# A change to a kernel

A Trainium2 kernel in raw Bass. Each change is traced through the code before it is run; then its result is given, and at the end why.

## The inputs

From the reference program:

~~~python
kernel_name = 'mk_seq_postln_d1_jaxref_r8_668b85'
~~~

The reference program's inputs, by name, type and shape:

~~~text
L0_attn_x: float32 [1, 2048, 128]
L0_attn_q_proj_weight: float32 [128, 128]
L0_attn_k_proj_weight: float32 [128, 128]
L0_attn_v_proj_weight: float32 [128, 128]
L0_attn_o_proj_weight: float32 [128, 128]
L0_ffn_ln1_w: float32 [128]
L0_ffn_ln1_b: float32 [128]
L0_ffn_w_qkv: float32 [128, 384]
L0_ffn_w_proj: float32 [128, 128]
L0_ffn_ln2_w: float32 [128]
L0_ffn_ln2_b: float32 [128]
L0_ffn_gate_w: float32 [128, 8]
L0_ffn_gate_b: float32 [8]
L0_ffn_w1: float32 [8, 128, 512]
L0_ffn_w2: float32 [8, 512, 128]
~~~

## The kernel

This version passes the check below. Parts that the changes do not touch are left out, as marked.

~~~python
from contextlib import ExitStack
import numpy as np
import concourse.bass as bass
from concourse import mybir
ALU = mybir.AluOpType
ACT = mybir.ActivationFunctionType
AX = mybir.AxisListType
F32 = mybir.dt.float32
BF16 = mybir.dt.bfloat16
U32 = mybir.dt.uint32
I32 = mybir.dt.int32
S = 2048
D = 128
H = 16
DK = D // H
E = 8
HID = 4 * D
EPS = 1e-5
THETA = 10000.0
P = 128
NP = 3
ROWS = NP * NP * DK
SHIFT_ROW = 96
KR = SHIFT_ROW + 1
BLK = 512
NB = S // BLK
TB = BLK // P
G = 4
HG = H // G
SCALE = float(1.0 / np.sqrt(DK))
VW = DK + 1
NSUB = 64
RING = 4
UNDER = 64.0 / SCALE
SPAN = 124.0 / SCALE
WSLOTS = 3
PSLOTS = 4
SIDE_FIRST, SIDE_LAST = 19, 31
PADW = 4096
TURN_STEP = 3
UNROLLED = 2
def steps_of(causal, qb):
    return TB * (qb + 1) if causal else S // P
def first_step(causal, qb):
    return sum(G * steps_of(causal, b) for b in range(qb))
def ring_steps(causal, qb):
    return sum(1 + (G - UNROLLED) * steps_of(causal, b) for b in range(qb))
def pre_step(c):
    n, steps = 2 * TB * E, SIDE_LAST + 1 - SIDE_FIRST
    return next(k for k in range(steps) if n * (k + 1) // steps >= (c + 1) * E) + SIDE_FIRST - S // P
def build(nc, xT_d, x_d, wa_d, wo_d, wqkv_d, wproj_d, ln1w_d, ln1b_d, ln2w_d, ln2b_d, gw_d, gb_d,
          w1_d, w2_d, cos_d, sin_d, ident_d, blk_d, cmask_d, iota_d, pad_d, out_d):
    ctx = ExitStack()
    with ctx:
        def sb(name, shape, dt=F32):
            return ctx.enter_context(nc.sbuf_tensor(name, shape, dt))
        def sem(name):
            return ctx.enter_context(nc.semaphore(name))
        KA = sb("key_rows", [P, H * S], BF16)
        QA = sb("query_rows", [P, 2 * H * BLK], BF16)
        parts = sb("parts", [P, 4 * NP * BLK], BF16)
        q3 = parts[:, 0:2 * NP * BLK].rearrange("p (s j t) -> p s j t", s=2, j=NP)
        k3 = parts[:, 2 * NP * BLK:].rearrange("p (s j t) -> p s j t", s=2, j=NP)
        wring = parts[:, :].bitcast(F32).rearrange("p (s e n) -> p s e n", s=WSLOTS, e=E)
        V = sb("values", [P, (S // P) * H * VW])
        vring = sb("values_ring", [P, RING, HG, VW])
        Pr = sb("probs", [P, 2, HG, BLK])
        xn = sb("x_rows", [P, S // P, D])
        early = sb("early_late", [P, 3 * S])
# ... lines 70 to 87 left out
        tg = sqk[:, 0:4 * BLK].bitcast(F32).rearrange("p (n t) -> p n t", n=2)
        zb = sb("z_rows", [P, TB, D])
        att = sb("attn_rows", [P, TB, D])
        hT = sb("h_cols", [P, BLK])
        yb = wa[:, 0:TB * D].rearrange("p (i d) -> p i d", i=TB)
        ident = sb("ident", [P, P])
        blkf = sb("blk_f", [P, H])
        blk = sb("blk", [P, H], BF16)
        cmask = sb("cmask", [P, P])
        masked = sb("masked", [P, P])
        ln = sb("ln_wb", [P, 4])
        gw = sb("gate_w", [P, E])
        gb = sb("gate_b", [P, E])
        iota = sb("iota", [P, E])
        rec = sb("recip", [P, 2, TB, 2])
        mnat = sb("row_max", [P, TB, H])
        mpart = sb("row_max_parts", [P, 2])
        nq = sb("q_norms", [P, S // P, H])
        low = sb("row_low", [P, S // P, H])
        bound = sb("row_bound", [P, S // P, H])
        shf = sb("row_shift", [P, S // P, H])
        sw = Pr[:, :, :, :].rearrange("p s h t -> p (s h t)")[:, 0:3 * S // P * H].rearrange(
            "p (n k h) -> p n k h", n=3, k=S // P)
        kmx = sb("k_norm_max", [H, 2])
        kdg = sb("k_norm_diag", [H, H])
        kmb = sb("k_norm_rows", [P, H])
        oks = sb("row_ok", [P, 2])
        negc = sb("neg_shift", [H, S], BF16)
        negf = sb("neg_shift_final", [H, BLK], BF16)
        onesf = sb("ones_f", [P, P])
        flags = sb("flags", [1, 2], I32)
        st = sb("ln_stats", [P, TB, 6])
        mv = sb("ln_meanvar", [P, TB, 2])
        nw = sb("ln_newton", [P, 4, TB])
        lg = sb("logits", [P, TB, E])
        mx8 = sb("logit_max", [P, TB, 8])
        ix8 = sb("logit_at", [P, TB, 8], U32)
        ixf = sb("logit_at_f", [P, TB])
        oh = sb("onehot", [P, TB, E])
        ohT = sb("onehot_T", [E, BLK], BF16)
        esel = sb("expert_rows", [E, E * P], BF16)
        k_scratch = nc.dram_tensor("k_scratch", (2, NP, DK, H, S), BF16, kind="Internal").ap()
        q_scratch = nc.dram_tensor("q_scratch", (2, NP, DK, H, S), BF16, kind="Internal").ap()
        ps = ctx.enter_context(nc.psum_tensor("ps", [P, 8, BLK], F32))
        def sums_bank(g):
            return ps[:, 4 + g % 2, :]
        ps6, ps7 = ps[:, 6, :], ps[:, 7, :]
        ps7r = ps7.rearrange("p (i d) -> p i d", i=TB)
        ld_a, ld_w, ld_x, ld_e, ld_pad = (sem(n) for n in ("ld_a", "ld_w", "ld_x", "ld_e", "ld_pad"))
        ld_b = [sem(f"ld_b{b}") for b in range(NB)]
        ld_m = [sem(f"ld_m{n}") for n in range(WSLOTS)]
        init, scratch_out = sem("init"), sem("scratch_out")
        dch, pch = sem("dve_chain"), sem("pool_chain")
        A = {}
        for a in (1, 2):
            s = {}
            for n in ("q_proj", "k_proj", "v_proj", "q_taken", "k_taken", "v_taken", "q_split", "k_split",
                      "sq_q", "sq_k", "nk_mm", "nk_max", "kdiag", "kmb_mm", "nq_mm", "nq_taken",
                      "shift", "shiftT", "negc", "ok", "ok_mm", "flag", "final",
                      "S", "exp", "pv", "v", "evac", "recip", "pt", "norm", "post_t", "post_e", "post_p",
                      "post_x"):
# ... lines 149 to 161 left out
        m_mk, m_ms, m_pd, m_pp, m_mm, m_xh, m_arg, m_tanh, m_hid, m_yT, m_yn, m_out, m_done = (
            sem(f"m_{n}") for n in ("mask_mm", "mask", "prod_dve", "prod_pool", "mm", "pre_copied",
                                    "tanh_arg", "tanh", "hid", "yT", "yn", "out", "done"))
        KAv = KA[:, :].rearrange("p (h t) -> p h t", h=H)
# ... lines 166 to 191 left out
            def to_scratch(p3, scratch, b):
                sp.dma_start(scratch[:, :, :, b * BLK:(b + 1) * BLK].rearrange("j d h t -> (d h) j t"), p3
                             ).then_inc(scratch_out, 16)
                parts_out[0] += 16
            def scratch_written():
                sp.wait_ge(scratch_out, parts_out[0])
            def key_rows(a, heads, t0, t1, done):
                src = k_scratch[a - 1].rearrange("j d h t -> (j d) h t")
                for i in range(NP):
                    for j in range(NP):
                        r = (i * NP + j) * DK
                        sp.dma_start(KAv[r:r + DK, heads, t0:t1], src[i * DK:(i + 1) * DK, heads, t0:t1]
                                     ).then_inc(done, 16)
            def query_rows(a, b):
                src = q_scratch[a - 1, :, :, :, b * BLK:(b + 1) * BLK].rearrange("j d h t -> (j d) h t")
                for i in range(NP):
                    r = i * NP * DK
                    sp.dma_start(QAv[r:r + NP * DK, b % 2, :, :], src).then_inc(A[a]["q_rows"][b % 2], 16)
            def shift_row(a, b):
                sp.wait_ge(A[a]["final"], b + 1)
                sp.dma_start(QAv[SHIFT_ROW:SHIFT_ROW + 1, b % 2, :, :], negf[:, :]).then_inc(A[a]["c_row"], 16)
            def slot_free(a, b):
                if b >= 2:
                    sp.wait_ge(A[a]["S"], 2 * first_step(a == 1, b - 1))
                elif a == 2:
                    sp.wait_ge(A[1]["S"], 2 * first_step(True, NB - 1 + b))
# ... lines 218 to 251 left out
            def expert_weights(n):
                b, c = n // (2 * TB), n % (2 * TB)
                if n >= WSLOTS:
                    sp.wait_ge(m_mm, (n - WSLOTS + 1) * E)
                u = slice(c % TB * P, (c % TB + 1) * P)
                src = w1_d[:, :, u] if c < TB else w2_d[:, u, :]
                sp.dma_start(wring[:, n % WSLOTS], src.rearrange("e p n -> p e n")).then_inc(ld_m[n % WSLOTS], 16)
            def rows_out(b):
                sp.wait_ge(m_out, b + 1)
                sp.dma_start(out_d[b * BLK:(b + 1) * BLK, :].rearrange("(i p) d -> p i d", p=P), zb[:, :, :]
                             ).then_inc(m_done, 16)
# ... lines 263 to 278 left out
        def _(pe):
            def mm(out, l, r, start=True, stop=True):
                return nc.tensor.matmul(out, l, r, start=start, stop=stop, skip_group_check=True)
            def turned(out, rows, m=P):
                for i in range(TB):
                    last = nc.tensor.transpose(out[0:m, i * P:(i + 1) * P], rows(i), ident[:, :])
                return last
            def project1(b):
                s = A[1]
                pe.wait_ge(ld_b[b], 48)
                src = xT[:, b * BLK:(b + 1) * BLK]
                for n in range(4):
                    name = "q" if n < 2 else "k"
                    pe.wait_ge(s[name + "_taken"], b)
                    mm(ps[:, n, :], wa[:, n * D:(n + 1) * D], src).then_inc(s[name + "_proj"], 1)
                pe.wait_ge(s["v_taken"], b)
                for i in range(TB):
                    last = mm(ps[:, 4, i * D:(i + 1) * D], src[:, i * P:(i + 1) * P], wa[:, 4 * D:5 * D])
                last.then_inc(s["v_proj"], 1)
            def project2(b):
                s = A[2]
                pe.wait_ge(hTs, b + 1)
                mm(ps6, wqkv[:, 0:D], hT[:, :]).then_inc(s["q_proj"], 1)
                mm(ps7, wqkv[:, D:2 * D], hT[:, :]).then_inc(s["k_proj"], 1)
            def project2_values(b):
                s = A[2]
                pe.wait_ge(s["q_taken"], b + 1)
                for i in range(TB):
                    last = mm(ps[:, 6, i * D:(i + 1) * D], hT[:, i * P:(i + 1) * P], wqkv[:, 2 * D:3 * D])
                last.then_inc(s["v_proj"], 1)
            def key_norms(a, b):
                s = A[a]
                if a == 1 and b == 0:
                    pe.wait_ge(init, 2)
                pe.wait_ge(s["sq_k"], b + 1)
                if a == 1:
                    pe.wait_ge(s["nk_max"], b)
                mm(ps[0:H, 7, :], blk[:, :], sq[:, 1, :]).then_inc(s["nk_mm"], 1)
            def key_bound(a):
                s = A[a]
                pe.wait_ge(s["kdiag"], 1)
                mm(ps[:, 7, 0:H], onesf[0:H, :], kdg[:, :]).then_inc(s["kmb_mm"], 1)
            def query_norms(a, b):
                s = A[a]
                pe.wait_ge(s["sq_q"], b + 1)
                pe.wait_ge(s["v_taken" if a == 2 else "nq_taken"], b + (a == 2))
                for n in range(2 if a == 1 else 1):
                    for i in range(TB):
                        at = (n * TB + i) * H
                        last = mm(ps[:, 6, at:at + H], sq[:, 2 * n, i * P:(i + 1) * P], blk[:, :])
                last.then_inc(s["nq_mm"], 1)
            def lows(b, i):
                t = b * TB + i
                if t == 0:
                    pe.wait_ge(kbd, 1)
                pe.wait_ge(A[2]["nq_taken"], b + 1)
                pe.wait_ge(low_taken, t)
                for c in range(H * NSUB // BLK):
                    last = mm(ps[:, 6 + c, :], q3[:, b % 2, 0, i * P:(i + 1) * P], kblk[:, c * BLK:(c + 1) * BLK])
                last.then_inc(low_mm, 1)
            def settle(a):
                s = A[a]
                key_bound(a)
                pe.wait_ge(s["shift"], 1)
                for b in range(NB):
                    if b:
                        pe.wait_ge(s["negc"], b)
                    turned(ps7, lambda i: shf[:, b * TB + i, :], H).then_inc(s["shiftT"], 1)
                pe.wait_ge(s["ok"], 1)
                mm(ps[0:1, 6, 0:1], oks[:, 1:2], onesf[:, 0:1]).then_inc(s["ok_mm"], 1)
            def keys_there(a, qb):
                if a == 1 and qb == 0:
                    pe.wait_ge(ld_pad, 16 * (H * S + 2 * H * BLK) // 2 // PADW)
                if a == 1:
                    pe.wait_ge(A[1]["k_rows"][qb % 2], 16 * NP * NP * (qb // 2 + 1))
                elif qb == 0:
                    pe.wait_ge(k_early, 16 * NP * NP * G)
                    pe.wait_ge(A[2]["k_rows"][0], 16 * NP * NP)
            def general(a, qb, base):
                s = A[a]
                f = a - 1
                pe.wait_ge(s["flag"], 1)
                bad = pe.value_load(flags[0:1, f:f + 1], min_val=0, max_val=P)
                with pe.If(bad != 0):
                    keys_there(a, qb)
                    pe.wait_ge(s["q_rows"][qb % 2], 16 * NP * (qb // 2 + 1))
                    pe.wait_ge(s["exp"], 2 * base + 2)
                    with pe.Fori(0, H) as h:
                        for i in range(TB):
                            nk = qb * BLK + (i + 1) * P if a == 1 else S
                            pe.wait_ge(s["gen_f"][qb], h * TB + i + 1)
                            for c in range(0, nk, BLK):
                                n = min(BLK, nk - c)
                                last = mm(ps[:, c // BLK, 0:n],
                                          QA[0:ROWS, bass.ds(h * BLK + (qb % 2) * H * BLK + i * P, P)],
                                          KA[0:ROWS, bass.ds(h * S + c, n)])
                            last.then_inc(s["gen_s"][qb], 1)
                    pe.wait_ge(s["gen_f"][qb], H * TB + 1)
                    turned(ps7, lambda i: mnat[:, i, :], H).then_inc(s["gen_s"][qb], 1)
                    pe.wait_ge(s["gen_d"][qb], 2 * H * TB + 1 if a == 1 else 1)
            def scores(s, slot, g, kt_at, t, lo, p):
                pe.wait_ge(s["exp"], 2 * t + p + 1)
                for hh in range(2):
                    h = g * HG + 2 * p + hh
                    last = mm(ps[:, 2 * p + hh, lo:BLK], KA[0:KR, bass.ds(h * S + kt_at, P)],
                              QA[0:KR, bass.ds(h * BLK + slot * H * BLK + lo, BLK - lo)])
                last.then_inc(s["S"], 1)
            def values(a, step, n, p):
                s = A[a]
                t, i, lo = step["t"], step["i"], step["lo"] // P
                if step["ring"] is not None and p == 0:
                    pe.wait_ge(s["v"], step["ring"])
                pe.wait_ge(s["exp"], 2 * t + p + 3)
                if step["cut"] is not None:
                    pe.wait_ge(s["dg"], step["cut"] + p)
                if step["start"] and p == 0 and n >= 2:
                    pe.wait_ge(s["norm"], n - 1)
                out = step["bank"]
                for odd in range(2):
                    first = max(0, (lo - odd + 1) // 2)
                    if first > 1:
                        continue
                    for hh in range(2):
                        h = 2 * p + hh
                        at = 32 * (2 * odd + hh)
                        w = vring[:, i, h, :] if step["ring"] is not None else Vv[:, step["kt"], step["g"] * HG + h, :]
                        src = Pr[:, i % 2, h, :].rearrange("k (j o q) -> k j o q", o=2, q=P)[:, first:, odd, :]
                        last = mm(out[at:at + VW, 2 * p * P + first * P:2 * (p + 1) * P], w, src,
                                  start=step["start"] and p == 0, stop=step["stop"])
                last.then_inc(s["pv"], 1)
            def turn(a, n, bank):
                s = A[a]
                pe.wait_ge(s["evac"], n + 1)
                turned(bank, lambda i: accs[:, i * P:(i + 1) * P]).then_inc(s["pt"], 1)
            def post_turn(a, qb):
                s = A[a]
                pe.wait_ge(s["norm"], G * (qb + 1))
                turned(ps6, lambda i: att[:, i, :]).then_inc(s["post_t"], 1)
            def post_project(a, qb):
                s = A[a]
                pe.wait_ge(s["post_e"], qb + 1)
                for i in range(TB):
                    last = mm(ps[:, 7, i * D:(i + 1) * D], attT[:, i * P:(i + 1) * P], (wo if a == 1 else wproj)[:, :])
                last.then_inc(s["post_p"], 1)
            def z_turn(b):
                pe.wait_ge(z, b + 1)
                turned(ps6, lambda i: zb[:, i, :]).then_inc(zT, 1)
            def m_turn(b):
                pe.wait_ge(m_z, b + 1)
                turned(ps6, lambda i: zb[:, i, :]).then_inc(m_zT, 1)
            def m_gate(b):
                pe.wait_ge(m_h, b + 1)
                for i in range(TB):
                    last = mm(ps[:, 7, i * E:(i + 1) * E], hT[:, i * P:(i + 1) * P], gw[:, :])
                last.then_inc(m_g, 1)
            def m_onehot(b):
                pe.wait_ge(m_oh, b + 1)
                turned(ps7, lambda i: oh[:, i, :], E).then_inc(m_ohT, 1)
            def m_masks(b, e0, e1):
                pe.wait_ge(m_ohTs, b + 1)
                for e in range(e0, e1):
                    pe.wait_ge(m_ms, b * E + max(0, e - 1))
                    mm(ps[:, 6 + e % 2, :], esel[:, e * P:(e + 1) * P], ohT[:, :]).then_inc(m_mk, 1)
            def m_products(b, k0, k1):
                for k in range(k0, k1):
# ... lines 444 to 457 left out
                    else:
                        out, start, stop = ps6, k == TB * E, k == 2 * TB * E - 1
                    mm(out, wring[:, (n // E) % WSLOTS, e, :], prod[:, n % PSLOTS, :], start, stop).then_inc(m_mm, 1)
            def m_back(b):
                pe.wait_ge(m_yT, b + 1)
                turned(ps7, lambda i: yT[:, i * P:(i + 1) * P]).then_inc(m_yn, 1)
            def group(a, qb, g, n, pending, side):
                s = A[a]
                causal = a == 1
                T = steps_of(causal, qb)
                t0 = first_step(causal, qb) + g * T
                full = qb if causal else NB
                looped = g >= UNROLLED
                ring0 = ring_steps(causal, qb) + 1 + (g - UNROLLED) * T if looped else None
                g_last = not looped and g == UNROLLED - 1
                def step(kb, i, diag, opening):
                    nonlocal pending
                    lo = i * P if diag else 0
                    at = kb * TB + i
                    for p in range(2):
                        scores(s, qb % 2, g, kb * BLK + i * P, t0 + at, lo, p)
                        if pending is not None:
                            values(a, pending, n, p)
                    pending = dict(t=t0 + at, i=i, lo=lo, g=g, bank=sums_bank(g), kt=at, ring=ring0 + at + 1 if looped else None,
                                   cut=2 * (n * TB + i) + 1 if diag else None, start=opening and i == 0, stop=False)
                    if opening and i == TURN_STEP and n:
                        turn(a, n - 1, sums_bank(g - 1))
                    for f in side.get(at, ()) if isinstance(kb, int) else ():
                        f()
                def steps(kb, diag, opening):
                    for i in range(TB):
                        step(kb, i, diag, opening)
                steps(0, full == 0, True)
                if full > 1:
                    if looped:
                        t_in, r_in = t0 + TB - 1, ring0 + TB
                        with pe.Fori(1, full) as kb:
                            pending = dict(pending, t=t_in + (kb - 1) * TB, ring=r_in + (kb - 1) * TB)
                            steps(kb, False, False)
                        pending = dict(pending, t=t0 + full * TB - 1, ring=ring0 + full * TB)
                    else:
                        for kb in range(1, full):
                            steps(kb, False, False)
                if causal and full > 0:
                    steps(full, True, False)
                return dict(pending, stop=True, **({"ring": ring_steps(causal, qb) + 1} if g_last else {}))
            def attention(a, side):
                causal = a == 1
                s = A[a]
                general(a, 0, 0)
                pending = None
                for qb in range(NB):
                    base, T = first_step(causal, qb), steps_of(causal, qb)
                    keys_there(a, qb)
                    if not causal and qb == 0:
                        pe.wait_ge(v_moved, 1)
                    pe.wait_ge(s["q_rows"][qb % 2], 16 * NP * (qb // 2 + 1))
                    pe.wait_ge(s["c_row"], 16 * (qb + 1))
                    todo = side(qb)
                    for g in range(G):
                        here = {p - g * T: f for p, f in todo.items() if g * T <= p < (g + 1) * T}
                        if g == 1 and qb + 1 < NB:
                            general(a, qb + 1, base + T)
                        pending = group(a, qb, g, G * qb + g, pending, here)
                for p in range(2):
                    values(a, pending, 0, p)
                turn(a, G * NB - 1, sums_bank(G - 1))
            def side1(qb):
                if qb == 0:
                    return {}
                b = qb - 1
                todo = {5: [lambda: post_turn(1, b)], 7: [lambda: post_project(1, b)], 14: [lambda: z_turn(b)],
                        16: [lambda: project2(b)], 18: [lambda: project2_values(b)],
                        20: [lambda: key_norms(2, b), lambda: query_norms(2, b)]}
                for i in range(TB):
                    todo[21 + i] = [lambda i=i: lows(b, i)]
                return todo
            def side2(qb):
                if qb == 0:
                    return {}
                b = qb - 1
                todo = {5: [lambda: post_turn(2, b)], 7: [lambda: post_project(2, b)], 10: [lambda: m_turn(b)],
                        11: [lambda: m_gate(b)], 13: [lambda: m_onehot(b)]}
                for e in range(0, E, 2):
                    todo[14 + e // 2] = [lambda e=e: m_masks(b, e, e + 2)]
                first, last, n = SIDE_FIRST, SIDE_LAST, 2 * TB * E
                cuts = [n * k // (last + 1 - first) for k in range(last + 2 - first)]
                for k in range(last + 1 - first):
                    todo.setdefault(first + k, []).append(lambda k=k: m_products(b, cuts[k], cuts[k + 1]))
                todo[33] = [lambda: m_back(b)]
                return todo
            pe.wait_ge(ld_a, 16)
            for b in range(NB + 1):
                if b < NB:
                    project1(b)
                if b:
                    key_norms(1, b - 1)
                    query_norms(1, b - 1)
            settle(1)
            attention(1, side1)
            b = NB - 1
# ... lines 559 to 579 left out
        def _(act):
            def exps(a, t, i, lo):
                s = A[a]
                for p in range(2):
                    act.wait_ge(s["pv"], 2 * t + p + 5)
                    act.wait_ge(s["S"], 2 * t + p + 1)
                    nc.scalar.activation(Pr[:, i % 2, 2 * p:2 * p + 2, lo:BLK], ps[:, 2 * p:2 * p + 2, lo:BLK],
                                         ACT.Exp, scale=SCALE).then_inc(s["exp"], 1)
            def group(a, qb, g, side):
                causal = a == 1
                full = qb if causal else NB
                t0 = first_step(causal, qb) + g * steps_of(causal, qb)
                def steps(kb, diag):
                    for i in range(TB):
                        exps(a, t0 + kb * TB + i, i, i * P if diag else 0)
                        if isinstance(kb, int):
                            for f in side.get(kb * TB + i, ()):
                                f()
                if full and isinstance(g, int) and side:
                    for kb in range(full):
                        steps(kb, False)
                elif full:
                    with act.Fori(0, full) as kb:
                        steps(kb, False)
                if causal:
                    steps(full, True)
            def pre_copy(b, c):
                act.wait_ge(m_mm, b * 2 * TB * E + (c + 1) * E)
                if c == 0 and b:
                    pass
                nc.scalar.activation(hid[:, c, :], ps[:, 6 + c % 2, :], ACT.Copy).then_inc(m_xh, 1)
            def tanh(b, c):
                act.wait_ge(m_arg, b * TB + c + 1)
                nc.scalar.activation(tg[:, c % 2, :], tg[:, c % 2, :], ACT.Tanh,
                                     scale=float(np.sqrt(2.0 / np.pi))).then_inc(m_tanh, 1)
# ... lines 615 to 644 left out
        def _(pool):
            chain = [0]
            def link(ins):
                chain[0] += 1
                ins.then_inc(pch, 1)
                pool.wait_ge(pch, chain[0])
# ... lines 651 to 665 left out
            def cut(t, i):
                s = A[1]
                for p in range(2):
                    pool.wait_ge(s["exp"], 2 * t + p + 3)
                    pool.sem_inc(dg_seen, 1)
                    at = Pr[:, i % 2, 2 * p:2 * p + 2, i * P:(i + 1) * P]
                    nc.gpsimd.affine_select(out=at, in_=at, compare_op=ALU.is_ge, fill=0.0, base=0,
                                            pattern=[[0, 2], [1, P]], channel_multiplier=-1).then_inc(s["dg"], 1)
            def group(a, qb, g, ring):
                s = A[a]
                causal = a == 1
                full = qb if causal else NB
                t0 = first_step(causal, qb) + g * steps_of(causal, qb)
                def copy_in(kb, i):
                    t = t0 + kb * TB + i
                    pool.wait_ge(s["pv"], 2 * t + 2)
                    nc.gpsimd.tensor_copy(
                        vring[:, i, :, :],
                        V[:, bass.ds((kb * TB + i) * H * VW + g * HG * VW, HG * VW)].rearrange(
                            "p (h w) -> p h w", h=HG)).then_inc(s["v"], 1)
                def steps(kb, diag):
                    for i in range(TB):
                        if ring:
                            copy_in(kb, i)
                        if diag:
                            cut(t0 + kb * TB + i, i)
                if full and ring:
                    with pool.Fori(0, full) as kb:
                        steps(kb, False)
                if causal:
                    steps(full, True)
                if not ring and g == UNROLLED - 1:
                    copy_in(steps_of(causal, qb) // TB - 1, TB - 1)
# ... lines 699 to 712 left out
            link(nc.gpsimd.memset(V[:, :], 1.0))
            nc.gpsimd.memset(oks[:, :], 0.0).then_inc(init, 1)
            for a in (1, 2):
                pool.sem_inc(A[a]["pv"], 2 * RING)
# ... lines 717 to 737 left out
        def _(dve):
            chain = [0]
            def link(ins):
                chain[0] += 1
                ins.then_inc(dch, 1)
                dve.wait_ge(dch, chain[0])
            tt, ts, copy = nc.vector.tensor_tensor, nc.vector.tensor_scalar, nc.vector.tensor_copy
            def mark(ins, s, n):
                ins.then_inc(s, 1)
                dve.wait_ge(s, n)
            def rsqrt(y, v, h, t, turns):
                link(ts(y.bitcast(I32), v.bitcast(I32), -0.5, 1597463007.0, ALU.mult, ALU.add))
                link(ts(h, v, -0.5, None, ALU.mult))
                for _ in range(turns):
                    link(tt(t, y, y, ALU.mult))
                    link(tt(t, t, h, ALU.mult))
                    link(nc.vector.scalar_tensor_tensor(out=y, in0=t, scalar=1.5, in1=y, op0=ALU.add, op1=ALU.mult))
            def layernorm(dst, src):
# ... lines 756 to 761 left out
                v, y, h, t = (nw[:, n, :] for n in range(4))
                link(ts(v, mv[:, :, 1], EPS, None, ALU.add))
                rsqrt(y, v, h, t, 3)
                for i in range(TB):
                    ins = ts(dst[:, i, :], src[:, i, :], mv[:, i, 0:1], nw[:, 1, i:i + 1], ALU.subtract, ALU.mult)
                return ins
            def cut_in_parts(work, p3, square):
                link(copy(p3[:, 0, :], work))
                link(tt(square, work, work, ALU.mult))
                link(tt(work, work, p3[:, 0, :], ALU.subtract))
                link(copy(p3[:, 1, :], work))
                return tt(p3[:, 2, :], work, p3[:, 1, :], ALU.subtract)
            def split1(b):
                s = A[1]
                c = slice(b * BLK, (b + 1) * BLK)
                dve.wait_ge(ld_b[b], 48)
                dve.wait_ge(s["k_proj"], 2 * b + 2)
# ... lines 779 to 783 left out
                tt(qa[:, :], ps[:, 0, :], cos[:, c], ALU.mult)
                mark(tt(qr[:, :], ps[:, 1, :], sin[:, c], ALU.mult), s["q_taken"], b + 1)
                if b >= 2:
                    dve.wait_ge(s["k_rows"][b % 2], 16 * NP * NP * (b // 2))
# ... lines 788 to 792 left out
                tt(sq[:, 2, :], q3[:, b % 2, 0, :], k3[:, b % 2, 0, :], ALU.mult).then_inc(s["sq_q"], 1)
            def take_key_norms(a, b):
                s = A[a]
                dve.wait_ge(s["nk_mm"], b + 1)
                mark(nc.vector.tensor_reduce(kmx[:, (b > 0):(b > 0) + 1], ps[0:H, 7, :], AX.X, ALU.max),
                     s["nk_max"], b + 1)
                if b:
                    link(tt(kmx[:, 0:1], kmx[:, 0:1], kmx[:, 1:2], ALU.max))
            def spread_key_norms(a):
                s = A[a]
                ts(kdg[:, :], ident[0:H, 0:H], kmx[:, 0:1], 1.03, ALU.mult, ALU.mult).then_inc(s["kdiag"], 1)
                dve.wait_ge(s["kmb_mm"], 1)
                link(copy(kmb[:, :], ps[:, 7, 0:H]))
            def take_query_norms(a, b):
                s = A[a]
                tiles = slice(b * TB, (b + 1) * TB)
                v = ps[:, 6, 0:2 * TB * H].rearrange("p (n i h) -> p n i h", n=2, i=TB)
                dve.wait_ge(s["nq_mm"], b + 1)
                if a == 1:
                    copy(low[:, tiles, :], v[:, 1])
                mark(copy(nq[:, tiles, :], v[:, 0]), s["nq_taken"], b + 1)
            def shift(a):
                s = A[a]
                q2, lo, u, c = nq[:, :, :], low[:, :, :], bound[:, :, :], shf[:, :, :]
                w = [sw[:, k] for k in range(3)]
                km = kmb[:, :].unsqueeze(1).to_broadcast([P, S // P, H])
                link(tt(u, q2, km, ALU.mult))
                link(ts(u, u, 1e-20, None, ALU.add))
                rsqrt(w[0], u, w[1], w[2], 2)
                link(tt(u, u, w[0], ALU.mult))
                mark(nc.vector.scalar_tensor_tensor(out=c, in0=u, scalar=-UNDER, in1=lo, op0=ALU.add, op1=ALU.max),
                     s["shift"], 1)
                link(tt(u, u, lo, ALU.subtract))
                link(nc.vector.scalar_tensor_tensor(out=u, in0=q2, scalar=1e-10, in1=u, op0=ALU.mult, op1=ALU.max))
                link(nc.vector.scalar_tensor_tensor(out=u, in0=km, scalar=1e-10, in1=u, op0=ALU.mult, op1=ALU.max))
                link(ts(u, u, SPAN, None, ALU.is_le))
                link(nc.vector.tensor_reduce(oks[:, 0:1], u, AX.XY, ALU.min))
                ts(oks[:, 1:2], oks[:, 0:1], -1.0, 1.0, ALU.mult, ALU.add).then_inc(s["ok"], 1)
            def take_shift(a, b):
                s = A[a]
                dve.wait_ge(s["shiftT"], b + 1)
                mark(ts(negc[:, b * BLK:(b + 1) * BLK], ps[0:H, 7, :], -1.0, None, ALU.mult), s["negc"], b + 1)
            def take_ok(a):
                s = A[a]
                dve.wait_ge(s["ok_mm"], 1)
                mark(copy(flags[0:1, a - 1:a], ps[0:1, 6, 0:1]), s["flag"], 1)
            def settle(a):
                spread_key_norms(a)
                shift(a)
                for b in range(NB):
                    take_shift(a, b)
                take_ok(a)
            def general(a, qb):
                s = A[a]
                f = a - 1
                if qb:
                    dve.wait_ge(s["c_row"], 16 * qb)
                elif a == 2:
                    dve.wait_ge(A[1]["c_row"], 16 * NB)
                bad = dve.value_load(flags[0:1, f:f + 1], min_val=0, max_val=P)
                with dve.If(bad != 0):
                    dve.sem_inc(s["gen_f"][qb], 1)
                    with dve.Fori(0, H) as h:
                        for i in range(TB):
                            dve.wait_ge(s["gen_s"][qb], h * TB + i + 1)
                            to = mnat[:, i, bass.ds(h, 1)]
                            if a == 1:
                                at, seen = i * P, (h * TB + i) * 2
                                tt(masked[:, :], ps[:, qb, at:at + P], cmask[:, :], ALU.add)
                                flat = ps[:, :, :].rearrange("p b t -> p (b t)")
                                n = qb * BLK + at
                                if n:
                                    ins = nc.vector.tensor_reduce(mpart[:, 0:1], flat[:, 0:n], AX.X, ALU.max)
                                else:
                                    ins = nc.vector.memset(mpart[:, 0:1], -3e38)
                                mark(ins, s["gen_d"][qb], seen + 1)
                                mark(nc.vector.tensor_reduce(mpart[:, 1:2], masked[:, :], AX.X, ALU.max),
                                     s["gen_d"][qb], seen + 2)
                                tt(to, mpart[:, 0:1], mpart[:, 1:2], ALU.max).then_inc(s["gen_f"][qb], 1)
                            else:
                                nc.vector.tensor_reduce(to, ps[:, 0:4, :], AX.XY, ALU.max).then_inc(s["gen_f"][qb], 1)
                    dve.wait_ge(s["gen_s"][qb], H * TB + 1)
                    mark(ts(negc[:, qb * BLK:(qb + 1) * BLK], ps[0:H, 7, :], -1.0, None, ALU.mult),
                         s["gen_d"][qb], 2 * H * TB + 1 if a == 1 else 1)
                copy(negf[:, :], negc[:, qb * BLK:(qb + 1) * BLK]).then_inc(s["final"], 1)
            def evac(a, done, g):
                s = A[a]
                dve.wait_ge(s["pv"], 2 * (RING + done))
                copy(accs[:, :], sums_bank(g)).then_inc(s["evac"], 1)
            def norm(a, n, g):
                s = A[a]
                dve.wait_ge(s["pt"], n + 1)
                v = sums_bank(g).rearrange("q (p i h c) -> q p i h c", p=2, i=TB, h=2)
                mark(nc.vector.reciprocal(rec[:, :, :, :], v[:, :, :, :, DK]), s["recip"], n + 1)
                for p in range(2):
                    o = att[:, :, (g * HG + 2 * p) * DK:(g * HG + 2 * p + 2) * DK].rearrange("q i (h d) -> q i h d", h=2)
                    ins = tt(o, v[:, p, :, :, 0:DK], rec[:, p].unsqueeze(3).to_broadcast([P, TB, 2, DK]), ALU.mult)
                ins.then_inc(s["norm"], 1)
            def post(a, qb):
                s = A[a]
                dve.wait_ge(s["post_t"], qb + 1)
                copy(attT[:, :], ps6).then_inc(s["post_e"], 1)
                dve.wait_ge(s["post_p"], qb + 1)
                xb = xn[:, qb * TB:(qb + 1) * TB, :]
                if a == 1 and qb == 0:
                    dve.wait_ge(ld_x, 16)
                mark(tt(xb if a == 1 else yb[:, :, :], xb, ps7r, ALU.add), s["post_x"], qb + 1)
            def rows_to_h(b, due):
                xb = xn[:, b * TB:(b + 1) * TB, :]
                link(layernorm(xb, xb))
                due(11)
                layernorm(zb, xb).then_inc(z, 1)
            def split2(b, due):
                s = A[2]
                due(14)
                dve.wait_ge(zT, b + 1)
                ts(hT[:, :], ps6, ln[:, 0:1], ln[:, 1:2], ALU.mult, ALU.add).then_inc(hTs, 1)
                due(16)
                dve.wait_ge(s["q_proj"], b + 1)
# ... lines 912 to 928 left out
                if b == 0:
                    tt(kblk[:, :].rearrange("p (h t) -> p h t", h=H),
                       k3[:, 0, 0, 0:NSUB].unsqueeze(1).to_broadcast([P, H, NSUB]),
                       blk[:, :].unsqueeze(2).to_broadcast([P, H, NSUB]), ALU.mult).then_inc(kbd, 1)
                due(20)
                for work, p3, done in ((ka, k3, "k_split"), (qa, q3, "q_split")):
# ... lines 935 to 945 left out
            def route(b):
                xb = xn[:, b * TB:(b + 1) * TB, :]
                if b:
                    dve.wait_ge(m_done, 16 * b)
                layernorm(zb, yb).then_inc(m_z, 1)
                dve.wait_ge(m_zT, b + 1)
                ts(hT[:, :], ps6, ln[:, 2:3], ln[:, 3:4], ALU.mult, ALU.add).then_inc(m_h, 1)
                link(tt(xb, xb, yb[:, :, :], ALU.add))
                dve.wait_ge(m_g, b + 1)
# ... lines 955 to 966 left out
                dve.wait_ge(m_ohT, b + 1)
                copy(ohT[:, :], ps[0:E, 7, :]).then_inc(m_ohTs, 1)
            def masks(b, e0, e1):
                for e in range(e0, e1):
                    dve.wait_ge(m_mk, b * E + e + 1)
                    mark(copy(ms[:, e, :], ps[:, 6 + e % 2, :]), m_ms, b * E + e + 1)
            def products(b, c):
                for k in range(c * E, (c + 1) * E, 2):
                    n = b * 2 * TB * E + k
                    if n >= PSLOTS:
                        dve.wait_ge(m_mm, n - PSLOTS + 1)
                    tt(prod[:, n % PSLOTS, :], hT[:, :] if c < TB else hid[:, c - TB, :], ms[:, k % E, :], ALU.mult
                       ).then_inc(m_pd, 1)
            def gelu_arg(b, c):
                dve.wait_ge(m_xh, b * TB + c + 1)
                x, t = hid[:, c, :], tg[:, c % 2, :]
                link(tt(t, x, x, ALU.mult))
                link(ts(t, t, 0.044715, 1.0, ALU.mult, ALU.add))
                tt(t, t, x, ALU.mult).then_inc(m_arg, 1)
            def gelu(b, c):
                dve.wait_ge(m_tanh, b * TB + c + 1)
                x, t = hid[:, c, :], tg[:, c % 2, :]
                mark(nc.vector.scalar_tensor_tensor(out=x, in0=t, scalar=1.0, in1=x, op0=ALU.add, op1=ALU.mult),
                     m_hid, b * TB + c + 1)
            def experts(b, due):
                products(b, 0)
                due(19)
                products(b, 1)
                gelu_arg(b, 0)
                products(b, 2)
                gelu(b, 0)
                gelu_arg(b, 1)
                products(b, 3)
                gelu(b, 1)
                gelu_arg(b, 2)
                products(b, TB)
                gelu(b, 2)
                gelu_arg(b, 3)
                products(b, TB + 1)
                gelu(b, 3)
                products(b, TB + 2)
                products(b, TB + 3)
                dve.wait_ge(m_mm, (b + 1) * 2 * TB * E)
                due(32)
                ts(yT[:, :], ps6, 0.5, None, ALU.mult).then_inc(m_yT, 1)
            def finish(b):
                xb = xn[:, b * TB:(b + 1) * TB, :]
                dve.wait_ge(m_yn, b + 1)
                link(tt(xb, xb, ps7r, ALU.add))
                layernorm(zb, xb).then_inc(m_out, 1)
            def attention(a):
                causal = a == 1
                general(a, 0)
                for qb in range(NB):
                    base, T = first_step(causal, qb), steps_of(causal, qb)
                    at = [0]
                    def due(step):
                        while at[0] < 2 * G:
                            g, what = divmod(at[0], 2)
                            if step < (g + 1) * T + (TURN_STEP if what else 0):
                                return
                            if what == 0:
                                if g == 0 and qb + 1 < NB:
                                    general(a, qb + 1)
                                evac(a, base + (g + 1) * T, g)
                            elif g < G - 1:
                                norm(a, G * qb + g, g)
                            at[0] += 1
                    if qb:
                        norm(a, G * qb - 1, G - 1)
                        due(5)
                        post(a, qb - 1)
                        if causal:
                            rows_to_h(qb - 1, due)
                            split2(qb - 1, due)
                        else:
                            route(qb - 1)
                            masks(qb - 1, 0, 4)
                            due(16)
                            masks(qb - 1, 4, E)
                            experts(qb - 1, due)
                            finish(qb - 1)
                    due(G * T + TURN_STEP)
                norm(a, G * NB - 1, G - 1)
                post(a, NB - 1)
            nc.vector.memset(sums_bank(1), 0.0)
            nc.vector.memset(onesf[:, :], 1.0)
            dve.wait_ge(ld_w, 32)
            copy(blk[:, :], blkf[:, :]).then_inc(init, 1)
            for b in range(NB + 1):
                if b < NB:
                    split1(b)
                if b:
                    take_key_norms(1, b - 1)
                    take_query_norms(1, b - 1)
            settle(1)
            dve.wait_ge(ld_e, 16 * 11)
            copy(esel[:, :].rearrange("k (e p) -> k e p", e=E), ident[0:E, 0:E].unsqueeze(2).to_broadcast([E, E, P]))
            attention(1)
            b = NB - 1
            at_once = lambda step: None
            rows_to_h(b, at_once)
            split2(b, at_once)
            settle(2)
# ... lines 1071 to 1076 left out
def kernel(**inputs):
    import concourse.bacc as _bacc
    from concourse.bass_utils import run_bass_kernel_spmd as _run
    def by_column(w, swapped=False):
        w = np.asarray(w).reshape(D, H, DK // 2, 2)
        return (w[:, :, :, ::-1] if swapped else w).reshape(D, H, DK).transpose(0, 2, 1).reshape(D, D)
    x = inputs["L0_attn_x"].reshape(S, D)
    wq = np.asarray(inputs["L0_attn_q_proj_weight"]).T
# ... lines 1085 to 1087 left out
    inv = (1.0 / THETA ** (np.arange(0, DK, 2, dtype=np.float32) / np.float32(DK))).astype(np.float32)
    ang = np.arange(S, dtype=np.float32)[None, :] * inv[:, None]
    c, s = np.cos(ang).astype(np.float32), np.sin(ang).astype(np.float32)
    cos = np.repeat(np.repeat(c, 2, axis=0), H, axis=0)
    sin = np.repeat(np.stack([-s, s], axis=1).reshape(DK, S), H, axis=0)
    p = np.arange(P)
    given = dict(
# ... lines 1095 to 1098 left out
        gw=inputs["L0_ffn_gate_w"], gb=np.tile(np.asarray(inputs["L0_ffn_gate_b"]).reshape(1, E), (P, 1)),
# ... lines 1100 to 1103 left out
        iota=np.tile(np.arange(E, dtype=np.float32), (P, 1)),
# ... lines 1105 to 1108 left out
    for name, a in given.items():
        a = np.ascontiguousarray(a)
        arrays[f"in_{name}"] = a
        args.append(nc.dram_tensor(f"in_{name}", a.shape, mybir.dt.from_np(a.dtype), kind="ExternalInput").ap())
    out = nc.dram_tensor("out_0", (S, D), F32, kind="ExternalOutput").ap()
# ... lines 1114 to 1117 left out
~~~

## The check

Each version is built for the chip and then run in the instruction-level simulator with its race detector on. The run must end, and the outputs must be finite and agree with the reference within bounds. A version can fail by a data race, a semaphore race, a deadlock, NaN or inf, wrong values, a read of memory that it has not written, or a refusal by the build. The simulator fills memory that was never written with NaN and refuses most reads of bytes that still belong to an earlier tile. The race detector takes semaphore waits and drains, with what follows from them, as order. Queue order serves between TensorE's matmuls and transposes, except in the row-tile case below; on another engine it does not order a compute instruction's write after an earlier compute instruction's read, whatever the distance. It also counts as data races, when nothing orders them, two engines on one PSUM bank and 32-partition quadrant, reads included; two matmuls from different row tiles of one tiling mode into one bank and quadrant; and two Pool instructions in which different Q7 cores both read or both write the same 16 partitions, the cores being counted from each operand's start partition. A wait on an engine's compute instruction covers its earlier compute instructions. Most reads of SBUF or PSUM bytes last written under another tensor's name are refused, padding included.

## Change 1, to the kernel above

~~~diff
--- before.py
+++ after.py
@@ -106,8 +106,8 @@
         low = sb("row_low", [P, S // P, H])
         bound = sb("row_bound", [P, S // P, H])
         shf = sb("row_shift", [P, S // P, H])
-        sw = Pr[:, :, :, :].rearrange("p s h t -> p (s h t)")[:, 0:3 * S // P * H].rearrange(
-            "p (n k h) -> p n k h", n=3, k=S // P)
+        sw = [r.rearrange("p (k h) -> p k h", h=H) for r in (
+            zb[:, 0:2, :].rearrange("p i d -> p (i d)"), zb[:, 2:4, :].rearrange("p i d -> p (i d)"), hT[:, 0:2 * D])]
         kmx = sb("k_norm_max", [H, 2])
         kdg = sb("k_norm_diag", [H, H])
         kmb = sb("k_norm_rows", [P, H])
@@ -115,7 +115,7 @@
         negc = sb("neg_shift", [H, S], BF16)
         negf = sb("neg_shift_final", [H, BLK], BF16)
         onesf = sb("ones_f", [P, P])
-        flags = sb("flags", [1, 2], I32)
+        flags = sb("flags", [1, 4], I32)
         st = sb("ln_stats", [P, TB, 6])
         mv = sb("ln_meanvar", [P, TB, 2])
         nw = sb("ln_newton", [P, 4, TB])
@@ -336,16 +336,22 @@
                 for c in range(H * NSUB // BLK):
                     last = mm(ps[:, 6 + c, :], q3[:, b % 2, 0, i * P:(i + 1) * P], kblk[:, c * BLK:(c + 1) * BLK])
                 last.then_inc(low_mm, 1)
+            def shift_turn(a, b):
+                s = A[a]
+                pe.wait_ge(s["shift"], 1 + (b > 0))
+                if b:
+                    pe.wait_ge(s["negc"], b)
+                turned(ps7, lambda i: shf[:, b * TB + i, :], H).then_inc(s["shiftT"], 1)
+            def count_ok(a, n):
+                s = A[a]
+                pe.wait_ge(s["ok"], n)
+                if n == 2:
+                    pe.wait_ge(s["flag"], 1)
+                mm(ps[0:1, 6, 0:1], oks[:, 1:2], onesf[:, 0:1]).then_inc(s["ok_mm"], 1)
             def settle(a):
-                s = A[a]
                 key_bound(a)
-                pe.wait_ge(s["shift"], 1)
-                for b in range(NB):
-                    if b:
-                        pe.wait_ge(s["negc"], b)
-                    turned(ps7, lambda i: shf[:, b * TB + i, :], H).then_inc(s["shiftT"], 1)
-                pe.wait_ge(s["ok"], 1)
-                mm(ps[0:1, 6, 0:1], oks[:, 1:2], onesf[:, 0:1]).then_inc(s["ok_mm"], 1)
+                shift_turn(a, 0)
+                count_ok(a, 1)
             def keys_there(a, qb):
                 if a == 1 and qb == 0:
                     pe.wait_ge(ld_pad, 16 * (H * S + 2 * H * BLK) // 2 // PADW)
@@ -356,8 +362,8 @@
                     pe.wait_ge(A[2]["k_rows"][0], 16 * NP * NP)
             def general(a, qb, base):
                 s = A[a]
-                f = a - 1
-                pe.wait_ge(s["flag"], 1)
+                f = 2 * (a - 1) + (qb > 0)
+                pe.wait_ge(s["flag"], 1 + (qb > 0))
                 bad = pe.value_load(flags[0:1, f:f + 1], min_val=0, max_val=P)
                 with pe.If(bad != 0):
                     keys_there(a, qb)
@@ -516,15 +522,20 @@
                     todo = side(qb)
                     for g in range(G):
                         here = {p - g * T: f for p, f in todo.items() if g * T <= p < (g + 1) * T}
-                        if g == 1 and qb + 1 < NB:
-                            general(a, qb + 1, base + T)
+                        if g == G - 1 and qb + 1 < NB:
+                            general(a, qb + 1, base + (G - 1) * T)
                         pending = group(a, qb, g, G * qb + g, pending, here)
                 for p in range(2):
                     values(a, pending, 0, p)
                 turn(a, G * NB - 1, sums_bank(G - 1))
+            def side0(a):
+                at = {1: 4, 2: 6, 3: 7} if a == 1 else {1: 6, 2: 8, 3: 10}
+                todo = {at[b]: [lambda b=b: shift_turn(a, b)] for b in at}
+                todo[at[3] + 1] = [lambda: count_ok(a, 2)]
+                return todo
             def side1(qb):
                 if qb == 0:
-                    return {}
+                    return side0(1)
                 b = qb - 1
                 todo = {5: [lambda: post_turn(1, b)], 7: [lambda: post_project(1, b)], 14: [lambda: z_turn(b)],
                         16: [lambda: project2(b)], 18: [lambda: project2_values(b)],
@@ -534,7 +545,7 @@
                 return todo
             def side2(qb):
                 if qb == 0:
-                    return {}
+                    return side0(2)
                 b = qb - 1
                 todo = {5: [lambda: post_turn(2, b)], 7: [lambda: post_project(2, b)], 10: [lambda: m_turn(b)],
                         11: [lambda: m_gate(b)], 13: [lambda: m_onehot(b)]}
@@ -811,17 +822,19 @@
                 if a == 1:
                     copy(low[:, tiles, :], v[:, 1])
                 mark(copy(nq[:, tiles, :], v[:, 0]), s["nq_taken"], b + 1)
-            def shift(a):
-                s = A[a]
-                q2, lo, u, c = nq[:, :, :], low[:, :, :], bound[:, :, :], shf[:, :, :]
-                w = [sw[:, k] for k in range(3)]
-                km = kmb[:, :].unsqueeze(1).to_broadcast([P, S // P, H])
+            def shift(a, b0, b1):
+                s = A[a]
+                n = 1 + (b0 > 0)
+                tiles = slice(b0 * TB, b1 * TB)
+                q2, lo, u, c = nq[:, tiles, :], low[:, tiles, :], bound[:, tiles, :], shf[:, tiles, :]
+                w = [sw[k][:, 0:(b1 - b0) * TB, :] for k in range(3)]
+                km = kmb[:, :].unsqueeze(1).to_broadcast([P, (b1 - b0) * TB, H])
                 link(tt(u, q2, km, ALU.mult))
                 link(ts(u, u, 1e-20, None, ALU.add))
                 rsqrt(w[0], u, w[1], w[2], 2)
                 link(tt(u, u, w[0], ALU.mult))
                 mark(nc.vector.scalar_tensor_tensor(out=c, in0=u, scalar=-UNDER, in1=lo, op0=ALU.add, op1=ALU.max),
-                     s["shift"], 1)
+                     s["shift"], n)
                 link(tt(u, u, lo, ALU.subtract))
                 link(nc.vector.scalar_tensor_tensor(out=u, in0=q2, scalar=1e-10, in1=u, op0=ALU.mult, op1=ALU.max))
                 link(nc.vector.scalar_tensor_tensor(out=u, in0=km, scalar=1e-10, in1=u, op0=ALU.mult, op1=ALU.max))
@@ -832,19 +845,19 @@
                 s = A[a]
                 dve.wait_ge(s["shiftT"], b + 1)
                 mark(ts(negc[:, b * BLK:(b + 1) * BLK], ps[0:H, 7, :], -1.0, None, ALU.mult), s["negc"], b + 1)
-            def take_ok(a):
-                s = A[a]
-                dve.wait_ge(s["ok_mm"], 1)
-                mark(copy(flags[0:1, a - 1:a], ps[0:1, 6, 0:1]), s["flag"], 1)
+            def take_ok(a, n):
+                s = A[a]
+                dve.wait_ge(s["ok_mm"], n)
+                f = 2 * (a - 1) + n - 1
+                mark(copy(flags[0:1, f:f + 1], ps[0:1, 6, 0:1]), s["flag"], n)
             def settle(a):
                 spread_key_norms(a)
-                shift(a)
-                for b in range(NB):
-                    take_shift(a, b)
-                take_ok(a)
+                shift(a, 0, 1)
+                take_shift(a, 0)
+                take_ok(a, 1)
             def general(a, qb):
                 s = A[a]
-                f = a - 1
+                f = 2 * (a - 1) + (qb > 0)
                 if qb:
                     dve.wait_ge(s["c_row"], 16 * qb)
                 elif a == 2:
@@ -1026,7 +1039,7 @@
                             if step < (g + 1) * T + (TURN_STEP if what else 0):
                                 return
                             if what == 0:
-                                if g == 0 and qb + 1 < NB:
+                                if g == G - 2 and qb + 1 < NB:
                                     general(a, qb + 1)
                                 evac(a, base + (g + 1) * T, g)
                             elif g < G - 1:
@@ -1046,6 +1059,12 @@
                             masks(qb - 1, 4, E)
                             experts(qb - 1, due)
                             finish(qb - 1)
+                    else:
+                        shift(a, 1, NB)
+                        for b in range(1, NB):
+                            due(5 + 2 * b)
+                            take_shift(a, b)
+                        take_ok(a, 2)
                     due(G * T + TURN_STEP)
                 norm(a, G * NB - 1, G - 1)
                 post(a, NB - 1)
~~~

### Trace

**Step 1, the hunks in order.**
- `sw`: three [P, 16, 16] views, two over `zb` and one over `hT[:, 0:256]`, replace the `Pr` view.
- `flags`: [1, 2] becomes [1, 4].
- PE: `settle` is split into `shift_turn(a, b)` (bank 7; `shift`, `negc`, `shiftT`) and `count_ok(a, n)` (bank 6; `ok`, `flag`, `ok_mm`).
- PE `general`: flag column `2*(a-1)+(qb>0)`, wait `flag` >= 1 or 2.
- PE `attention`: `general` for the next block moves from g == 1 to g == 3, with base + 3T.
- PE: `side0(a)` puts the turns of blocks 1, 2, 3 at steps 4, 6, 7 (a = 1) or 6, 8, 10 (a = 2), and `count_ok(a, 2)` one step after the last.
- DVE: `shift(a, b0, b1)`, `take_ok(a, n)` and a shorter `settle`.
- DVE `general`: new flag column. In `due` the call moves to g == G - 2.
- DVE `attention`, qb = 0: `shift(a, 1, NB)`, then per b `due(5 + 2 * b)` and `take_shift(a, b)`, then `take_ok(a, 2)`.

**Step 2, the new scratch views.** `zb` is [P, 4, 128] F32, so each half flattens to 256 columns and `h=H` gives k = 16. `hT[:, 0:2 * D]` gives the same. Slices `[:, 0:4, :]` and `[:, 0:12, :]` match the tile slices of `nq`, `low` and `bound` (4 and 12 tiles). In `rsqrt`, y is written before it is read: y from v = u, then h, then t. So no unwritten byte of `zb` or `hT` is read. All are SBUF F32 operands at partition 0, legal for VectorE, and the bitcast keeps 4-byte elements. For a = 1, no printed use of `zb` or `hT` precedes. For a = 2, `zb` was last read by `z_turn(3)`, and `split2` waits `zT` before it goes on. `hT` was last read by `project2_values(3)`; the wait on `v_proj` would sit in left-out lines of `split2`, so that one is not judged.

**Step 3, `oks` and bank 6.** Does the second `shift` overwrite `oks` while PE reads it? `take_ok(a, 1)` has `dve.wait_ge(s["ok_mm"], n)` with n = 1, ahead of the second `shift` on the same queue, so the first matmul has finished reading. `count_ok(a, 2)` has `pe.wait_ge(s["flag"], 1)`, so the copy out of bank 6 is complete before the second matmul writes there. `ok` is raised once per `shift` call, to 1 and then 2, and the waits agree.

**Step 4, flags.** Columns are 0 and 1 for a = 1, 2 and 3 for a = 2, all inside [1, 4]. The copy writes `flags[0:1, f:f + 1]` with f = 2(a-1)+n-1. `general` for qb = 0 waits `flag` >= 1, later ones wait 2 on PE. On DVE, `general(a, 1)` is reached through `due` at g = 2, threshold 3T = 12 for a = 1. The calls in the qb = 0 loop are due(7), due(9) and due(11), so it is first reached after `take_ok(a, 2)`, whose `mark` waits for its own copy. That closes the flag's order.

**Step 5, `shf` and bank 7.** The turn of block 0 waits `shift` >= 1 and later ones wait 2. `mark(..., s["shift"], n)` follows the whole tile range for n. Bank 7's prior reader for turn b is `take_shift(a, b - 1)`, covered by `pe.wait_ge(s["negc"], b)`; for b = 1, if the path through `general(a, 0)` is taken, it is that `general`, covered by PE's wait on `gen_d`. The data order is sound. That wait, however, now sits inside the attention pipeline and needs its own trace.

**Step 6, PE schedule for a = 1, qb = 0.** `steps_of(True, 0)` = 4, so T = 4 and there are 16 steps. Positions 4, 6, 7 fall in group g = 1 at local 0, 2, 3; position 8 is g = 2, local 0. With full = 0, `steps(0, True, True)` uses integer kb = 0, so all side functions are emitted. In program order:
- Step 4 (g 1, i 0): scores, `values` of t = 3, then `shift_turn(1, 1)`: waits `shift` >= 2 and `negc` >= 1.
- Step 5: scores, values.
- Step 6 (i 2): scores, values, then `shift_turn(1, 2)`: waits `negc` >= 2.
- Step 7 (i 3): scores, values, then, by `if opening and i == TURN_STEP and n:` with n = 1, `turn(a, 0, bank)`, which raises `pt` to 1; then `shift_turn(1, 3)`.

**Step 7, DVE schedule for the same block.** `settle(1)` brings `negc` to 1 through `take_shift(1, 0)`. The only increments of `negc` in the printed code are in `take_shift`; `general` marks `gen_d` instead. In `attention(1)`, after `general(1, 0)`, `shift(1, 1, 4)` runs and raises `shift` to 2. Then b = 1 calls `due(7)`:
- at = 0: g 0, what 0, threshold 4. 7 < 4 is false, so `evac(1, 4, 0)` waits `pv` >= 2*(4+4) = 16. Pool supplies 8, and t = 0..3 supply 8, the last in PE step 4. Met.
- at = 1: g 0, what 1, threshold 4 + 3 = 7. 7 < 7 is false, so `norm(1, 0, 0)` is emitted, with `dve.wait_ge(s["pt"], n + 1)`, that is `pt` >= 1.
- at = 2: threshold 8, return.

Only then comes `take_shift(1, 1)`, which would raise `negc` to 2.

**Step 8, can the two meet?** PE at step 6 waits `negc` >= 2, which DVE raises only after `norm(1, 0, 0)`. That norm waits `pt` >= 1, raised by PE's `turn` in step 7, behind the step 6 wait on PE's own queue. Could a boundary be off by one? The test is strict `<`, and 5 + 2*1 = 7 equals 4 + TURN_STEP, so the norm is included. Could `pt` start above zero? Its consumer waits n + 1 for n = 0 and the evacuated sums must be turned first; the printed preload names only `pv`. Neither ScalarE nor Pool raises either semaphore in a printed line. The cycle holds on every schedule and for any flag value, since the path through `general` changes neither count.

**Step 9, the remaining places.** For a = 2, T = 16, and due(7), due(9), due(11) all lie below the first threshold of 16, so DVE does no evacuation between the takes. PE turns at 6, 8, 10 would be answered at once. The next-block `general` at g = 3 on PE pairs with DVE's, which is placed before `evac` of g = 2. PE turns group 2 only in step 3 of group 3, after its `general`, so neither waits on the other there. `exp` >= 2*(base+3T)+2 matches the start of group 3.

**Step 10, weighing.** No race or illegal operand appears before the cycle. The scratch reuse is ordered for a = 1, and the unseen `v_proj` wait concerns a later phase. The fault met first is the certain one: in the first query block of attention 1, PE waits for `negc` = 2 at step 6 while DVE waits for `pt` = 1 from step 7. The forecast is that the run will stall there and never end.

Verdict before the run: it deadlocks (chance of passing: 3 in 100).

### Result

The version deadlocked.

~~~text
DeadlockException: Deadlock detected!
simulate(): machine quiescent with 22 timeline(s) still parked — deadlock:
  core 0 I-11555: parked on SemWait { wait: SyncWait { sync_type: semaphore, id: 140, ant_name: Some("a1_exp"), wait_mode: sem_ge_imm, wait_value: Some(17), wait_reg: None }, receive_overhead_ns: 8 }
  core 0 I-13468: parked on SemWait { wait: SyncWait { sync_type: semaphore, id: 145, ant_name: Some("a1_pt"), wait_mode: sem_ge_imm, wait_value: Some(1), wait_reg: None }, receive_overhead_ns: 7 }
  core 0 I-150: parked on SemWait { wait: SyncWait { sync_type: semaphore, id: 138, ant_name: Some("a1_final"), wait_mode: sem_ge_imm, wait_value: Some(2), wait_reg: None }, receive_overhead_ns: 0 }
  core 0 I-646: parked on SemWait { wait: SyncWait { sync_type: semaphore, id: 134, ant_name: Some("a1_negc"), wait_mode: sem_ge_imm, wait_value: Some(2), wait_reg: None }, receive_overhead_ns: 29 }
[cut]
~~~

## Trying a fix

Step 8 found this cycle: the lines "a1_negc" >= 2 and "a1_pt" >= 1 are its two ends. The fault is `due(5 + 2 * b)`; its 9 repeats the slip, as `evac` 1 needs step 8, behind step 7's wait for `negc` 3. The message is cut.

~~~diff
--- before.py
+++ after.py
@@ -1063,5 +1063,5 @@
                         shift(a, 1, NB)
                         for b in range(1, NB):
-                            due(5 + 2 * b)
+                            due(4 + b)
                             take_shift(a, b)
                         take_ok(a, 2)
~~~

For a = 1 the calls become due(5), due(6), due(7): `evac` 0 needs only `values` of step 4, ahead of the first turn; takes 1 and 2 follow; `norm` 0 then meets the `turn` of step 7, whose two waits are already answered. `take_ok` needs step 8, and `evac` 1 comes after it. For a = 2 all three stay below 16. The remaining risk is a later fault hidden so far: the moved `general`, or scratch order resting on left-out `split2` lines. Chance of passing: 84 in 100.

The patched version passed the check.

The pass, in the simulator and not on a chip, confirms that the cycle is gone: the patch cures it. In the first block of attention 1, VectorE's evacuation of group 1 now follows `take_ok(a, 2)`; no hunk is given up. In the forecast, "whose two waits" is inexact: `turn` waits only `evac`, and `negc` 3 belongs to `shift_turn(1, 3)`. `side0` and `due(4 + b)` remain separate tables to keep in step.

## Why change 1 failed

Each queue stops at its own unmet wait, so work behind it cannot supply what the other engine awaits; this comes from the code. Before the change, `settle` finished every turn and take before attention began, so no `evac` or `norm` stood between them. A chip would hang too, since the waits can never be satisfied, a cause of hangs that the Trainium skill names ("Debugging Trainium Hangs").

The trace in hindsight. The forecast of a deadlock was right, and steps 6 to 8 decided it.

Step 8 assumed that `pt` has no preload in left-out lines; the message settles this, as the wait for 1 is still parked. Step 2 left the `v_proj` wait in `split2` open. The failing run stopped earlier; the patched version keeps that scratch, so its pass settles the point for the simulator only.

Step 9's view of attention 2 and of the moved `general` was likewise not reached by the failing run. The patched version keeps that placement and passed, but the messages do not show whether the `bad != 0` path was taken. On that path PE's `general(1, 2)` stands ahead of `lows(0, 3)` of step 24 in the second block, which step 9 did not weigh; whether VectorE's `general` can then come in time rests on left-out lines of `split2`.

To carry over. When work is interleaved into two engines' pipelines by step number, list both queues in program order and compare each catch-up threshold, equality included, with the step where the other engine issues the awaited increment and with the waits ahead of it. Do this for each block size; here the smallest, where T is 4, held the fault.
